# A change to a kernel

A Trainium2 kernel in raw Bass for eight cores. Each change is traced through the code before it is run; then its result is given, and at the end why.

## The inputs

From the reference program:

~~~python
kernel_name = 'mk_seq_preln_d1_jaxref_1024_4bc10d'
def setup_inputs(seed: int = 0):
    np.random.seed(seed)
    _w = jnp.asarray
    def _L0_attn_setup():
        import jax, jax.numpy as jnp
        import numpy as np
        B, T, C = (2, 2048, 1024)
        H, HS = (16, 64)
        key = jax.random.key(seed)
        k1, k2, k3, k4 = jax.random.split(key, 4)
        x = jax.random.normal(k1, (B, T, C), dtype=jnp.float32)
        w_qkv = jax.random.normal(k2, (H, 3 * HS, C), dtype=jnp.float32) * C ** (-0.5)
        w_proj = jax.random.normal(k3, (C, C), dtype=jnp.float32) * C ** (-0.5)
        b_proj = jax.random.normal(k4, (C,), dtype=jnp.float32) * 0.01
        return {'x': x, 'w_qkv': w_qkv, 'w_proj': w_proj, 'b_proj': b_proj}
    _L0_attn_in = _L0_attn_setup()
    def _L0_ffn_setup():
        import jax, jax.numpy as jnp
        import numpy as np
        D_IN, D_HID = (1024, 4096)
        def _ternary(key, shape):
            return jax.random.randint(key, shape, -1, 2).astype(jnp.float32)
        def _tlin(x, w, s):
            return jnp.einsum('bsi,oi->bso', x, w) * s
        key = jax.random.key(seed)
        ks = jax.random.split(key, 12)
        inv = lambda fan: 1.0 / np.sqrt(fan).astype(np.float32)
        return {'x': jax.random.normal(ks[0], (4, 2048, D_IN), dtype=jnp.float32), 'w1_w': _ternary(ks[1], (D_HID, D_IN)), 'w1_s': jax.random.uniform(ks[2], (D_HID,), dtype=jnp.float32) * inv(D_IN), 'w2_w': _ternary(ks[3], (D_HID, D_IN)), 'w2_s': jax.random.uniform(ks[4], (D_HID,), dtype=jnp.float32) * inv(D_IN), 'h1_w': _ternary(ks[5], (D_HID, D_HID)), 'h1_s': jax.random.uniform(ks[6], (D_HID,), dtype=jnp.float32) * inv(D_HID), 'h2_w': _ternary(ks[7], (D_HID, D_HID)), 'h2_s': jax.random.uniform(ks[8], (D_HID,), dtype=jnp.float32) * inv(D_HID), 'w3_w': _ternary(ks[9], (D_IN, D_HID)), 'w3_s': jax.random.uniform(ks[10], (D_IN,), dtype=jnp.float32) * inv(D_HID)}
    _L0_ffn_in = _L0_ffn_setup()
    _d = {
        "L0_attn_x": _L0_attn_in["x"],
        "L0_attn_w_qkv": _L0_attn_in["w_qkv"],
        "L0_attn_w_proj": _L0_attn_in["w_proj"],
        "L0_attn_b_proj": _L0_attn_in["b_proj"],
        "L0_ffn_w1_w": _L0_ffn_in["w1_w"],
        "L0_ffn_w1_s": _L0_ffn_in["w1_s"],
        "L0_ffn_w2_w": _L0_ffn_in["w2_w"],
        "L0_ffn_w2_s": _L0_ffn_in["w2_s"],
        "L0_ffn_h1_w": _L0_ffn_in["h1_w"],
        "L0_ffn_h1_s": _L0_ffn_in["h1_s"],
        "L0_ffn_h2_w": _L0_ffn_in["h2_w"],
        "L0_ffn_h2_s": _L0_ffn_in["h2_s"],
        "L0_ffn_w3_w": _L0_ffn_in["w3_w"],
        "L0_ffn_w3_s": _L0_ffn_in["w3_s"],
    }
    _x0 = _d["L0_attn_x"]
    _d["L0_attn_x"] = jax.random.normal(jax.random.fold_in(jax.random.key(seed), 1), (16, 2048, 1024), dtype=_x0.dtype)
    del _x0
    return _d
~~~

## The kernel

This version passes the check below. Parts that the changes do not touch are left out, as marked.

~~~python
from contextlib import ExitStack
import numpy as np
import concourse.bass as bass
import concourse.mybir as mybir
from concourse.bass_utils import run_bass_kernel_spmd
F32 = mybir.dt.float32
BF16 = mybir.dt.bfloat16
AF = mybir.ActivationFunctionType
ALU = mybir.AluOpType
AX = mybir.AxisListType
# ... lines 11 to 17 stand in the diff
        self.events, self.late, self.norms, self.fill = [], [], [], []
        for i in range(4):
            self.add("ld", 0, i)
        for item in self.prepare(0, NQT):
            self.add(*item)
        second = self.pass_of(1)
        for qc in range(NQC):
            side = []
            if qc + 1 < NQC:
                side += self.prepare(qc + 1, NQT)
            if qc == NQC - 1:
                for c in range(1, NQC):
                    side += self.qk(1, c) + second[c]
                for c in range(NQC):
                    side += self.qk(2, c)
                for tp in range(NQT // 4):
                    side += self.v(1, tp)
            elif qc == NQC - 2:
                side += self.qk(1, 0) + second[0]
            self.weave(0, self.main(qc), [side])
        for g in range(1, G):
            side, lns = [], []
# ... lines 40 to 45 stand in the diff
            if g // 2 + 1 < G // 2:
                half = NQT // 4
                for tp in range(half * (g % 2), half * (g % 2) + half):
                    self.fill.insert(3 * (tp % half) + 2, ("v", g // 2 + 1, tp))
            if g < NHP - 1 and B > 1:
                each = -(-NQT // (NHP - 3))
                tiles = range((g - 1) * each, min(g * each, NQT))
                lns = [("ld", 1, i) for i in tiles]
# ... lines 54 to 64 stand in the diff
            self.value(self.late.pop(0))
        for item in self.norms:
            self.add(*item)
        self.number, self.slot, self.before = {}, {}, {}
        last = {}
        holder, ended = [None, None, None], [0, 0]
        for at, e in enumerate(self.events):
# ... lines 72 to 78 stand in the diff
                ended[k] = len(self.events) if kind == "pj" else at
            elif kind == "res":
                ended[self.slot["pj", e[1], 0]] = at
            elif kind in ("q", "k", "v") and e[3] == 0:
                self.before[e] = holder[2]
                holder[2] = e
        self.total = last
    def add(self, *event):
        kind = event[0]
        self.events.append(event)
        if kind in ("q", "k", "v") and event[3] == 1:
# ... lines 90 to 95 stand in the diff
        return [(qc, h, kt) for h in range(2) for kt in range(4 * qc + 4)]
    def qk(self, g, tt):
        return [(kind, g, tt, c) for kind in ("q", "k") for c in range(2)]
    def v(self, vg, tp):
        return [("v", vg, tp, c) for c in range(2)]
    def first_pass(self, g, qc):
        out = [("s1", g, qt, kc) for qt in range(4 * qc, 4 * qc + 4) for kc in range(qc + 1)]
        return out + [("nm", g, qc)]
    def pass_of(self, g):
# ... lines 105 to 111 stand in the diff
        for i in range(4 * qc, 4 * qc + 4):
            if i + 4 < NQT:
# ... lines 114 to 122 stand in the diff
        done = [0] * len(streams)
        spare = max(0, len(self.fill) - 2 * self.NQC)
        pieces = []
        given = 0
        for n, (qc, h, kt) in enumerate(items):
            self.add("s2", g, qc, h, kt)
            self.late.append((g, qc, h, kt))
            for k, stream in enumerate(streams):
# ... lines 131 to 144 left out
            if len(self.late) > 3:
                last = self.value(self.late.pop(0))
# ... lines 147 to 160 left out
        g, qc, h, kt = item
# ... lines 162 to 169 left out
def build(cfg):
    B, T, C, H, DH, SW = (cfg[k] for k in ("B", "T", "C", "H", "DH", "SW"))
    NCC, NQT, NQC, NHP, TOK, ND = C // 128, T // 128, T // 512, H // 2, B * T, DH // 128
# ... lines 173 to 179 stand in the diff
    def inp(name, shape):
        return dt(name, shape, F32, kind="ExternalInput").ap()
    x_in = inp("x", [TOK, C])
    wqk_in = inp("wqkT", [NHP, 128, NCC * 256])
    wv_in = inp("wvT", [NHP // 2, 128, NCC * 256])
    wproj_in = inp("wprojT", [128, NCC * C])
    bproj_bc = inp("bproj_bc", [128, C])
# ... lines 187 to 192 left out
    ident_in = inp("ident", [128, 128])
    mask_in = inp("mask", [128, 128])
    out_hbm = dt("out", [TOK, C], F32, kind="ExternalOutput").ap()
    x1_hbm = dt("x1_scratch", [TOK, C], F32, kind="Internal").ap()
    oT_hbm = dt("oT_scratch", [NHP, 128, TOK], BF16, kind="Internal").ap()
    xn2_hbm = dt("xn2_scratch", [TOK, C], BF16, kind="Internal").ap()
# ... lines 199 to 206 left out
    def sb(name, n, dtype=BF16):
        a = nc.alloc_sbuf_tensor_at(name, [128, n], dtype, offset=at[0]).ap()
        at[0] = (at[0] + n * (2 if dtype == BF16 else 4) + 31) // 32 * 32
        return a
    ident, mask = sb("ident_s", 128), sb("mask_s", 128)
# ... lines 212 to 215 left out
    w3sv = sb("w3sv", NCC, F32)
    stats = [sb(f"stats{k}", 12, F32) for k in range(2)]
    mv = [sb(f"mv{k}", 2, F32) for k in range(4)]
# ... lines 219 to 225 stand in the diff
    QB = [sb("QB0", T)]
    wqk = [sb(f"wqk{k}", NCC * 256) for k in range(2)]
    wv = [sb(f"wv{k}", NCC * 256) for k in range(2)]
    QB += [sb(f"QB{k}", T) for k in range(1, 3)]
    KA, KB = ([sb(f"{n}{k}", T) for k in range(3)] for n in ("KA", "KB"))
    Vb = [sb(f"V{k}", NQT * 2 * 192) for k in range(2)]
    Pt = [sb(f"Pt{k}", 512) for k in range(8)]
    nmz = [sb(f"nmz{k}", 512) for k in range(2)]
# ... lines 234 to 238 left out
    xa = [sb(f"xa{k}", C, F32) for k in range(4)]
    xn = [sb(f"xn{k}", C) for k in range(2)]
    endA = at[0]
# ... lines 242 to 255 stand in the diff
    yT = [sb(f"yT{k}", SW, F32) for k in range(2)]
# ... lines 257 to 272 stand in the diff
    sps = [spair[:, :512], spair[:, 512:]]
    ops, fillb = opair[:, :512], opair[:, 512:]
    def sem(name):
        return st.enter_context(nc.semaphore(name))
    s_const, s_constf, s_half = sem("const_cast"), sem("const_loaded"), sem("half_set")
    s_zero, s_one = sem("zeros_set"), sem("ones_set")
    s_wqk = [sem(f"wqk_loaded{k}") for k in range(2)]
    s_wv = [sem(f"wv_loaded{k}") for k in range(2)]
    s_cw = {n: sem(f"{n}_cast") for n in ("w12", "h1", "h2", "w3")}
    s_xa = [sem(f"xa_loaded{k}") for k in range(4)]
# ... lines 283 to 288 stand in the diff
    s_nt, s_nr = sem("max_rows"), sem("max_rows_copied")
    s_s2, s_ex, s_av, s_o = sem("scores2"), sem("exp_done"), sem("value_step"), sem("value_done")
    s_n0 = sem("o_copied")
# ... lines 292 to 302 stand in the diff
    s_y, s_ye, s_yt = sem("w3_group"), sem("y_done"), sem("y_transposed")
    s_x2l = [sem(f"x2_loaded{k}") for k in range(2)]
    s_x2, s_out = sem("x2_ready"), sem("out_stored")
    def psum_free(t, event):
        before = plan.before[event]
        if before is None:
            return
        kind = before[0]
        if kind == "s1":
# ... lines 312 to 317 stand in the diff
            t.wait_ge(s_qe, 2 * num["qe", before[1], before[2]])
        elif kind == "k":
            t.wait_ge(s_ke, 2 * num["ke", before[1], before[2]])
        else:
            t.wait_ge(s_ve2, num["ve", before[1], before[2]])
# ... lines 323 to 336 stand in the diff
        p.wait_ge(s_half, 1)
        casts = []
        for n in range(0, ND, 4):
            casts.append(("w12", w12B[n:n + 4].rearrange("a p n -> (a p) n"),
                          w12_in[n:n + 4].rearrange("a p n -> (a p) n")))
        for name, to, of, count in (("h1", h1B, h1_in, ND), ("h2", h2B, h2_in, ND), ("w3", w3B, w3_in, NCC)):
# ... lines 343 to 349 stand in the diff
            if e[0] == "s2" and e[1] > started:
                g = started = e[1]
                if g == G - NHP:
                    p.wait_ge(s_k, num["ke", g - 1, NQC - 1])
                    p.wait_ge(s_v, num["ve", g // 2 - 1, NQT // 2 - 1])
                    p.dma_start(out=wprojS, in_=wproj_in, max_dma_last_dim=8192).then_inc(s_wp, 16)
            elif e[0] == "qe" and e[2] == 0 and 1 <= e[1] < G - 1:
                to = e[1] + 1
                p.wait_ge(s_k, num["ke", to - 2, NQC - 1])
                p.dma_start(out=wqk[to % 2], in_=wqk_in[to % NHP]).then_inc(s_wqk[to % 2], 16)
            elif e[0] == "ve" and e[2] == 0 and 1 <= e[1] < G // 2 - 1:
                to = e[1] + 1
                p.wait_ge(s_v, num["ve", to - 2, NQT // 2 - 1])
                p.dma_start(out=wv[to % 2], in_=wv_in[to % (NHP // 2)]).then_inc(s_wv[to % 2], 16)
            elif e[0] == "zero":
                set_zero(p, e[1])
            if e[0] == "s2" and e[1] > 0 and e[3:] in ((0, 0), (1, 0)) and e[2] >= NQC - 2:
                part = 2 * (e[2] - NQC + 2) + e[3] + 1
                upto = (4 * (e[1] - 1) + part) * early // (4 * (G - 1))
                if upto > given:
                    p.wait_ge(s_ex, num[e] - 4)
                for name, to, of in casts[given:upto]:
                    p.dma_start(out=to, in_=of, max_dma_last_dim=8192).then_inc(s_cw[name], 16)
                given = upto
            elif e[0] == "ln":
                ln_scale(p, e[1] * NQT + e[2])
# ... lines 376 to 382 stand in the diff
            elif e[0] == "pb":
                add_bias(p, e[1])
            elif e[0] == "pa":
                normalise_row(p, e[1])
        for oc in range(ND):
# ... lines 388 to 417 stand in the diff
        p.tensor_scalar(out=vare[n % 2], in0=mv[n % 4][:, 1:2], scalar1=1e-5, scalar2=None,
                        op0=ALU.add).then_inc(s_ve, 1)
        p.wait_ge(s_ve, n + 1)
        if n >= 2:
            p.wait_ge(s_ap, n - 1)
        p.tensor_tensor(out=rstd[n % 2], in0=vare[n % 2], in1=half, op=ALU.pow).then_inc(s_rs, 1)
    def ln_apply(eng, n, src, dst):
        eng.tensor_scalar(out=dst, in0=src, scalar1=mv[n % 4][:, 0:1], scalar2=rstd[n % 2],
                          op0=ALU.subtract, op1=ALU.mult).then_inc(s_ap, 1)
    def scale_out(p, event):
        g, qc = event[1:]
        u = g * NQC + qc
# ... lines 430 to 434 left out
    def sync_program(e):
        started = False
        for ev in plan.events:
            if ev[0] == "ld":
                n = ev[1] * NQT + ev[2]
                if n >= 4:
                    e.wait_ge(s_ap, n - 3)
                e.dma_start(out=xa[n % 4], in_=x_in[n * 128:(n + 1) * 128, :]).then_inc(s_xa[n % 4], 16)
            elif ev[0] == "ln" and not started:
                started = True
# ... lines 445 to 451 stand in the diff
                e.dma_start(out=xnT[b % 2].rearrange("p (cc x) -> p cc x", x=T)[:, :, i * 128:(i + 1) * 128],
                            in_=xn[n % 2], transpose=True).then_inc(s_xt[n % 2], 16)
            elif ev[0] == "n3":
                g, qc = ev[1:3]
                u = g * NQC + qc
                e.wait_ge(s_n3, num[ev])
                e.dma_start(out=oT_hbm[g % NHP][:, g // NHP * T + qc * 512: g // NHP * T + qc * 512 + 512],
                            in_=oT[u % 4]).then_inc(s_ot[u % 4], 16)
            elif ev[0] == "pl":
                q = ev[1]
                if q == 0:
                    e.wait_ge(s_ap, B * NQT)
                    for k in range(4):
                        e.wait_ge(s_ot[k], 16 * ((G - NHP) * NQC // 4))
                load_tile(e, q)
            elif ev[0] == "pa":
                q = ev[1]
                store_x1(e, q)
                e.wait_ge(s_ap, B * NQT + q + 1)
# ... lines 471 to 478 stand in the diff
        for s in range(NSW):
            for n in range(W12N):
                if s == 0 and n == 0:
                    e.wait_ge(s_cw["w12"], 16 * (ND // 4))
                if s == 0 and n == 2:
                    e.wait_ge(s_av, plan.total["av"])
                if n >= 3:
                    e.wait_ge(s_gb, (s * ND + 2 * (n - 2)) * TH)
                elif s > 0:
                    e.wait_ge(s_y, (s * NCC - 2 + n) * TH)
# ... lines 489 to 492 left out
                    for f in range(s * NCC - 3, s * NCC):
                        store_out(e, f)
# ... lines 495 to 513 stand in the diff
                for oc in range(ND):
                    u = layer * ND + oc
                    if u >= 3:
                        e.wait_ge(s_g, (s * 2 * ND + u - 2) * TH)
                    else:
                        e.wait_ge(s_gb, (s * ND + 2 * (W12N - 2 + u)) * TH)
# ... lines 520 to 523 left out
            if s == 0:
                e.wait_ge(s_cw["w3"], 16 * (NCC // 2))
            for oc in range(NCC):
                if oc >= 3:
                    e.wait_ge(s_y, (s * NCC + oc - 2) * TH)
                else:
                    e.wait_ge(s_g, (s * 2 * ND + 2 * ND - 2 + oc) * TH)
# ... lines 531 to 535 left out
                    store_out(e, s * NCC + oc - 3)
        for f in range(NSW * NCC - 3, NSW * NCC):
# ... lines 538 to 571 stand in the diff
            e.dma_start(out=x2v[:, :, k * C // 2:(k + 1) * C // 2],
                        in_=view[:, :, k * C // 2:(k + 1) * C // 2]).then_inc(s_x2l[k], 16)
    def store_out(e, f):
        s, oc = f // NCC, f % NCC
        e.wait_ge(s_x2, f + 1)
        view = out_hbm[s * SW:(s + 1) * SW, :].rearrange("(i p) c -> p i c", p=128)
        e.dma_start(out=view[:, :, oc * 128:(oc + 1) * 128],
                    in_=x2.rearrange("p (i c) -> p i c", c=C)[:, :, oc * 128:(oc + 1) * 128]).then_inc(s_out, 16)
    def proj_qk(t, kind, g, tt, c):
        b = g // NHP
        if c == 0:
            t.wait_ge(s_wqk[g % 2], 16 * (g // 2 + 1))
            ln_ready(t, b, 4 * tt + 3)
            psum_free(t, (kind, g, tt, 0))
        part = 0 if kind == "q" else 1
        for cc in range(c * (NCC // 2), (c + 1) * (NCC // 2)):
            m = t.matmul(fillb, wqk[g % 2][:, cc * 256 + part * 128: cc * 256 + part * 128 + 128],
                         xnT[b % 2][:, cc * T + tt * 512: cc * T + tt * 512 + 512],
                         start=(cc == 0), stop=(cc == NCC - 1))
        if c == 1:
            m.then_inc(s_q if kind == "q" else s_k, 1)
    def proj_v(t, vg, tp, c):
        b = vg * 2 // NHP
        tok = 2 * tp + c
        if c == 0:
            t.wait_ge(s_wv[vg % 2], 16 * (vg // 2 + 1))
            ln_ready(t, b, tok + 1)
            psum_free(t, ("v", vg, tp, 0))
        for cc in range(NCC):
            m = t.matmul(fillb[:, c * 256: c * 256 + 256],
                         xnT[b % 2][:, cc * T + tok * 128: cc * T + tok * 128 + 128],
# ... lines 603 to 608 stand in the diff
        diag = kc == qt // 4
        w = (qt % 4 + 1) * 128 if diag else 512
        t.wait_ge(s_qe, 2 * num["qe", g, qt // 4])
        t.wait_ge(s_ke, 2 * num["ke", g, qt // 4])
        psum_free(t, event)
        pair = ((QB[k3][64:128], KB[k3][64:128]), (QA[k3][0:64], KA[k3][0:64]))
        for i, (q, k) in enumerate(pair):
            m = t.matmul(slot(event)[:, i * 512: i * 512 + w], q[:, qt * 128:(qt + 1) * 128],
                         k[:, kc * 512: kc * 512 + w], start=True, stop=not diag)
        if diag:
            for i in range(2):
                m = t.matmul(slot(event)[:, i * 512 + w - 128: i * 512 + w], ident, mask,
# ... lines 621 to 623 left out
        g, qc = event[1:]
# ... lines 625 to 631 left out
    def scores2(t, event):
        g, qc, h, kt = event[1:]
# ... lines 634 to 643 left out
        if diag:
            m = t.matmul(sps[n % 2][:, :128], mask, ident, start=False, stop=True)
        m.then_inc(s_s2, 1)
    def values(t, event):
        g, qc, h, kt = event[1:]
        n = num["s2", g, qc, h, kt]
        last = kt == 4 * qc + 3
        off = max(0, kt - 4 * qc) * 128
        if kt == 0:
            if g * NQC + qc > 0:
                before = (g, qc - 1) if qc > 0 else (g - 1, NQC - 1)
                emptied = num["n0", g, qc, 0] if h == 1 else num[("n0",) + before + (1,)]
                t.wait_ge(s_n0, emptied)
                t.wait_ge(s_n1, emptied)
            elif h == 1:
# ... lines 659 to 665 stand in the diff
        m = t.matmul(ops[:, off:512], v, Pt[n % 8][:, :512 - off], start=(kt == 0), stop=last)
        m.then_inc(s_av, 1)
# ... lines 668 to 674 stand in the diff
            m.then_inc(s_pj, 1)
    def finish_group(t, f):
        to = spair if f % 2 == 0 else opair
        t.wait_ge(s_ye, (f + 1) * TH)
        if f >= 2:
            t.wait_ge(s_x2, f - 1)
        for i in range(NTC):
            m = t.transpose(to[:, i * 128:(i + 1) * 128], yT[f % 2][:, i * 128:(i + 1) * 128], identf)
# ... lines 683 to 685 left out
    def tensor_program(t):
        t.wait_ge(s_const, 32)
        for e in plan.events:
            if e[0] in ("q", "k"):
# ... lines 690 to 695 stand in the diff
                max_rows(t, e)
            elif e[0] == "s2":
# ... lines 698 to 700 left out
            elif e[0] == "pj":
                q, c = e[1:]
# ... lines 703 to 715 stand in the diff
                t.wait_ge(s_wf[nw % 3], 16 * (nw // 3 + 1))
                for o in range(2):
                    oc = 2 * n + o
# ... lines 719 to 725 stand in the diff
                                    t.wait_ge(s_si, (u - 1) * TH + th + 1)
                                else:
                                    t.wait_ge(s_hm, (u - 1) * TH + th + 1)
                            if oc == 0 and s > 0:
                                t.wait_ge(s_ye, s * NCC * TH)
                            for cc in range(NCC):
                                w = o * 2 * NCC * 128 + part * NCC * 128 + cc * 128
                                m = t.matmul(fb(2 * part + th), wf[nw % 3][:, w:w + 128],
                                             xln2[:, cc * SW + th * 512: cc * SW + th * 512 + 512],
                                             start=(cc == 0), stop=(cc == NCC - 1))
# ... lines 736 to 743 stand in the diff
                            for c in range(4):
                                proj_piece(t, spair, q, c)
# ... lines 746 to 748 left out
            for layer in range(2):
                src = hT if layer == 0 else gT
                for oc in range(ND):
                    u = (s * 2 + layer) * ND + oc
                    t.wait_ge(s_wf[nw % 3], 16 * (nw // 3 + 1))
                    if oc == 0:
                        if layer == 0:
                            t.wait_ge(s_hm, (s + 1) * ND * TH)
                        else:
                            t.wait_ge(s_ge, u * TH)
                    for th in range(TH):
                        if oc >= 2:
                            t.wait_ge(s_ge, (u - 2) * TH + th + 1)
# ... lines 762 to 765 left out
                        m.then_inc(s_g, 1)
                    nw += 1
            t.wait_ge(s_ge, (s + 1) * 2 * ND * TH)
            for oc in range(NCC):
                u = s * NCC + oc
                t.wait_ge(s_wf[nw % 3], 16 * (nw // 3 + 1))
                for th in range(TH):
                    if oc >= 2:
                        t.wait_ge(s_ye, (u - 2) * TH + th + 1)
# ... lines 775 to 783 left out
    def ln_stats(v, n, src):
# ... lines 785 to 788 left out
        if n >= 4:
            v.wait_ge(s_ap, n - 3)
        v.bn_aggr(mv[n % 4], stats[n % 2][:, :6 * NST]).then_inc(s_mv, 1)
    def part_max(v, event):
        g, qt, kc = event[1:]
        qc, j = qt // 4, qt % 4
        w = (j + 1) * 128 if kc == qc else 512
        pm = pmax[(g * NQC + qc) % 2]
        v.wait_ge(s_s1, num[event])
# ... lines 798 to 800 left out
    def row_max(v, event):
        g, qc = event[1:]
# ... lines 803 to 805 left out
        v.wait_ge(s_mx, num["s1", g, 4 * qc + 3, qc])
# ... lines 807 to 811 left out
        step, g, qc, h = event
# ... lines 813 to 826 left out
    def set_ones(v, k):
        v.wait_ge(s_zero, k + 1)
        v.memset(KA[k][64:65], 1.0)
        v.memset(KB[k][0:1], 1.0).then_inc(s_one, 1)
    def vector_program(v):
        for k in range(2):
            v.memset(Vb[k].rearrange("p (a x) -> p a x", x=192)[:, :, 64:128], 1.0).then_inc(s_one, 1)
        for e in plan.events:
            if e[0] == "ln":
                n = e[1] * NQT + e[2]
                v.wait_ge(s_xa[n % 4], 16 * (n // 4 + 1))
                ln_stats(v, n, xa[n % 4])
            elif e[0] == "la" and e[1] == 0:
# ... lines 840 to 846 stand in the diff
            elif e[0] == "s1":
                part_max(v, e)
# ... lines 849 to 852 left out
            elif e[0] == "res":
                residual(v, e[1], slot(("pj", e[1], 0)))
        for s in range(NSW):
            for oc in range(ND):
                for th in range(TH):
                    n = (s * ND + oc) * TH + th
                    if n == 0 or n == (ND - 4) * TH:
                        v.wait_ge(s_n3, G * NQC)
                        for k in range(4):
                            v.wait_ge(s_ot[k], 16 * (G * NQC // 4))
# ... lines 863 to 868 left out
                if s == 0:
                    for q in tiles_after(oc):
# ... lines 871 to 876 left out
    def final_add(v, f):
        s, oc = f // NCC, f % NCC
        v.wait_ge(s_yt, f + 1)
        v.wait_ge(s_x2l[oc // (NCC // 2)], 16 * (s + 1))
        cols = x2.rearrange("p (i c) -> p i c", c=C)[:, :, oc * 128:(oc + 1) * 128]
        v.tensor_tensor(out=cols, in0=(spair if f % 2 == 0 else opair).rearrange("p (i c) -> p i c", c=128)[:, :NTC],
                        in1=cols, op=ALU.add).then_inc(s_x2, 1)
# ... lines 884 to 891 stand in the diff
        ln_stats(v, B * NQT + q, x1(q))
    def scalar_program(a):
        for e in plan.events:
            if e[0] == "qe":
                g, tt = e[1:]
                a.wait_ge(s_q, num[e])
                if g >= 3:
                    a.wait_ge(s_s2, num["s2", g - 3, NQC - 1, 1, NQT - 1])
# ... lines 900 to 903 left out
            elif e[0] == "ke":
                g, tt = e[1:]
                a.wait_ge(s_k, num[e])
                if g < 3:
# ... lines 908 to 913 stand in the diff
                dst = Vb[vg % 2].rearrange("p (a h d) -> p a h d", h=3, d=64)[:, 4 * tp:4 * tp + 4, 0:3:2, :]
                a.wait_ge(s_v, num[e])
                if vg >= 2:
                    a.wait_ge(s_av, num["av", 2 * vg - 3, NQC - 1, 1, NQT - 1])
                a.copy(dst, src).then_inc(s_ve2, 1)
            elif e[0] == "nr":
                g, qc = e[1:]
                src = slot(("nt", g, qc))
                a.wait_ge(s_nt, num[e])
                a.copy(QB[g % 3][0:1, qc * 512:(qc + 1) * 512], src[0:1, 0:512]).then_inc(s_nr, 1)
                a.copy(QA[g % 3][64:65, qc * 512:(qc + 1) * 512], src[64:65, 0:512]).then_inc(s_nr, 1)
            elif e[0] == "n0":
# ... lines 926 to 931 left out
                a.copy(oc_[u % 2][o], ops[o]).then_inc(s_n0, 1)
# ... lines 933 to 941 left out
        a.wait_ge(s_av, plan.total["av"])
        for s in range(NSW):
            for oc in range(ND):
                for th in range(TH):
                    n = (s * ND + oc) * TH + th
                    a.wait_ge(s_ga, n + 1)
                    if n >= TH:
                        a.wait_ge(s_hm, n - TH + 1)
                    a.activation(out=silu[:, th * 512:(th + 1) * 512], in_=fb(th), func=AF.Silu,
                                 scale=w1sv[:, oc:oc + 1]).then_inc(s_si, 1)
            for layer in range(2):
                dst, scale = (gT, h1sv) if layer == 0 else (hT, h2sv)
                for oc in range(ND):
                    for th in range(TH):
                        n = ((s * 2 + layer) * ND + oc) * TH + th
                        a.wait_ge(s_g, n + 1)
# ... lines 958 to 965 stand in the diff
                                     in_=fb((oc % 2) * 2 + th), func=AF.Gelu,
                                     scale=scale[:, oc:oc + 1]).then_inc(s_ge, 1)
            for oc in range(NCC):
                for th in range(TH):
                    n = (s * NCC + oc) * TH + th
                    a.wait_ge(s_y, n + 1)
                    if n // TH >= 2:
                        a.wait_ge(s_yt, n // TH - 1)
# ... lines 974 to 982 left out
def make_inputs(cfg, full_inputs):
    B, T, C, H, DH = (cfg[k] for k in ("B", "T", "C", "H", "DH"))
    NCC, NHP, ND = C // 128, H // 2, DH // 128
# ... lines 986 to 994 left out
    ident = np.eye(128, dtype=np.float32)
# ... lines 996 to 1000 left out
    common = dict(
        ident=ident, mask=np.triu(np.ones((128, 128), dtype=np.float32), k=1) * -1.0e9,
# ... lines 1003 to 1016 left out
def kernel(L0_attn_x, L0_attn_w_qkv, L0_attn_w_proj, L0_attn_b_proj,
# ... lines 1018 to 1034 left out
    B, T, C = cfg["B"], cfg["T"], cfg["C"]
    outs = [r["out"].reshape(B, T, C) for r in res.results]
    return np.concatenate(outs, axis=0)
~~~

## The check

Each version is built for the chip and then run in the instruction-level simulator with its race detector on. The run must end, and the outputs must be finite and agree with the reference within bounds. A version can fail by a data race, a semaphore race, a deadlock, NaN or inf, wrong values, a read of memory that it has not written, or a refusal by the build. The simulator fills memory that was never written with NaN and refuses most reads of bytes that still belong to an earlier tile. The race detector takes semaphore waits and drains, with what follows from them, as order. Queue order serves between TensorE's matmuls and transposes, except in the row-tile case below; on another engine it does not order a compute instruction's write after an earlier compute instruction's read, whatever the distance. It also counts as data races, when nothing orders them, two engines on one PSUM bank and 32-partition quadrant, reads included; two matmuls from different row tiles of one tiling mode into one bank and quadrant; and two Pool instructions in which different Q7 cores both read or both write the same 16 partitions, the cores being counted from each operand's start partition. A wait on an engine's compute instruction covers its earlier compute instructions. Most reads of SBUF or PSUM bytes last written under another tensor's name are refused, padding included.

## Change 1, to the kernel above

~~~diff
--- before.py
+++ after.py
@@ -11,7 +11,7 @@
 def real_cfg():
     return dict(B=2, T=2048, C=1024, H=16, DH=4096, SW=1024)
 class Plan:
-    def __init__(self, B, T, NHP, NTC):
+    def __init__(self, B, T, NHP, NTC, dist):
         NQT, self.NQC = T // 128, T // 512
         NQC = self.NQC
         G = B * NHP
@@ -40,6 +40,9 @@
             if g + 1 < G:
                 for part in self.pass_of(g + 1):
                     side += part
+                side.insert(4, ("nt", g, NQC - 1))
+            else:
+                side = [None] * 4 + [("nt", g, NQC - 1)] + [None] * 40
             if g + 2 < G:
                 for tt in range(NQC):
                     self.fill += [("q", g + 2, tt), ("k", g + 2, tt)]
@@ -54,11 +57,14 @@
                 for i in tiles:
                     lns += [("ln", 1, i), ("la", 1, i)]
             late = []
-            if g >= G - NHP:
-                each = NTC // NHP
-                for i in range((g - G + NHP) * each, (g - G + NHP + 1) * each):
-                    late += [("pl", i), ("pb", i)] + [("pj", i, c) for c in range(4)] + [("pa", i)]
-                late = [None] * len(late) + late
+            tiles = dist(g)
+            if tiles:
+                late = [("pl", i) for i in tiles[:2]] + [None] * (20 if len(tiles) == 1 else 4)
+                for i in tiles:
+                    late += [("pb", i)] + [("pj", i, c) for c in range(4)]
+                    if i + 2 in tiles:
+                        late.append(("pl", i + 2))
+                    late += [("pa", i)]
             items = [x for qc in range(NQC) for x in self.main(qc)]
             self.weave(g, items, [side, lns, late])
         while self.late:
@@ -72,7 +78,7 @@
             kind = e[0]
             n = last[kind] = last.get(kind, 0) + 1
             self.number[e] = n
-            if kind in ("s1", "nt") or (kind == "pj" and e[2] == 0):
+            if kind in ("s1", "nt", "tr") or (kind == "pj" and e[2] == 0):
                 k = 0 if ended[0] <= ended[1] else 1
                 self.slot[e], self.before[e] = k, holder[k]
                 holder[k] = e
@@ -90,6 +96,8 @@
             self.events.append((kind + "e",) + event[1:3])
         if kind == "nt":
             self.events.append(("nr",) + event[1:])
+        if kind == "tr":
+            self.events.append(("te", event[1]))
         if kind == "pj" and event[2] == 3:
             self.events.append(("res", event[1]))
     def main(self, qc):
@@ -105,7 +113,6 @@
         parts = [self.first_pass(g, qc) for qc in range(self.NQC)]
         for qc in range(self.NQC - 1):
             parts[qc + 1].insert(4, ("nt", g, qc))
-        parts[-1].append(("nt", g, self.NQC - 1))
         return parts
     def prepare(self, qc, NQT):
         out = []
@@ -114,9 +121,10 @@
                 out.append(("ld", 0, i + 4))
             out.append(("ln", 0, i))
             if i > 4 * qc:
-                out.append(("la", 0, i - 1))
-        out.append(("la", 0, 4 * qc + 3))
-        out += [("zero", k) for k in ((0, 1), (2,))[qc]] if qc < 2 else []
+                out += [("la", 0, i - 1), ("tr", i - 1)]
+        out += [("la", 0, 4 * qc + 3), ("tr", 4 * qc + 3)]
+        if qc < 3:
+            out.append(("zero", qc))
         return (out + self.qk(0, qc) + self.v(0, 2 * qc) + self.v(0, 2 * qc + 1) + self.first_pass(0, qc)
                 + [("nt", 0, qc)])
     def weave(self, g, items, streams):
@@ -173,7 +181,14 @@
     G, NSW = B * NHP, TOK // SW
     NTC, TH = SW // 128, SW // 512
     NST, NOH = C // 512, C // 512
-    plan = Plan(B, T, NHP, SW // 128)
+    NA = NQT
+    def dist(g):
+        if g == G - 1:
+            return range(NTC, NA)
+        if g == G - 2:
+            return range(4, NTC)
+        return range(g - G + 6, g - G + 7) if g >= G - 6 else range(0)
+    plan = Plan(B, T, NHP, NTC, dist)
     num = plan.number
     nc = bass.Bass("TRN2", target_bir_lowering=False)
     dt = nc.dram_tensor
@@ -219,7 +234,7 @@
     vare = [sb(f"vare{k}", 1, F32) for k in range(2)]
     rstd = [sb(f"rstd{k}", 1, F32) for k in range(2)]
     bbc = sb("bbc", C, F32)
-    oTl = [sb(f"oTl{k}", NHP * 128) for k in range(2)]
+    oTl = [sb(f"oTl{k}", NHP * 128) for k in range(3)]
     phase0 = at[0]
     xnT = [sb(f"xnT{b}", NCC * T) for b in range(2)]
     QA = [sb(f"QA{k}", T) for k in range(3)]
@@ -242,14 +257,14 @@
     at[0] = phase0
     xln2 = sb("xln2", NCC * SW)
     g0 = at[0]
-    gT = sb("gT", max(ND * SW, NCC * C + 6 * C + 4 * C, 4 * SW + 2 * NTC * C))
+    gT = sb("gT", max(ND * SW, NCC * C + 6 * C + 6 * C, 4 * SW + 2 * NTC * C))
     wf = [sb(f"wf{k}", max(ND * 128, 4 * NCC * 128)) for k in range(3)]
     silu = sb("silu", SW)
     hT = sb("hT", ND * SW)
     endF = at[0]
     at[0] = g0
     wprojS = sb("wprojS", NCC * C)
-    xb2 = [sb(f"xb{k}", C, F32) for k in range(2)]
+    xb2 = [sb(f"xb{k}", C, F32) for k in range(3)]
     x12 = [sb(f"x1{k}", C, F32) for k in range(2)]
     xn22 = [sb(f"xn2{k}", C) for k in range(2)]
     at[0] = g0
@@ -257,16 +272,16 @@
     x2 = sb("x2", NTC * C, F32)
     assert max(endA, endF, at[0]) <= nc.sbuf_usable_end, (endA, endF, at[0], nc.sbuf_usable_end)
     W12N, NT = ND // 2, TOK // 128
-    PER = -(-(NT - NTC) // max(1, ND - 8))
+    PER = -(-(NT - NA) // max(1, ND - 8))
     def xb(q):
-        return xa[q % 2] if q < NTC else xb2[q % 2]
+        return xa[q % 2] if q < NA else xb2[(q - NA) % 3]
     def x1(q):
-        return xa[2 + q % 2] if q < NTC else x12[q % 2]
+        return xa[2 + q % 2] if q < NA else x12[q % 2]
     def xn2(q):
-        return xn[q % 2] if q < NTC else xn22[q % 2]
+        return xn[q % 2] if q < NA else xn22[q % 2]
     def tiles_after(oc):
-        first = NTC + (oc - 2) * PER
-        return range(max(NTC, first), min(max(NTC, first + PER), NT)) if oc >= 2 else range(0)
+        first = NA + (oc - 2) * PER
+        return range(first, min(first + PER, NT)) if oc >= 2 else range(0)
     ring = [st.enter_context(nc.psum_tensor(f"ring{k}", [128, 1024], F32)).ap() for k in range(2)]
     spair = st.enter_context(nc.psum_tensor("spair", [128, 1024], F32)).ap()
     opair = st.enter_context(nc.psum_tensor("opair", [128, 1024], F32)).ap()
@@ -283,6 +298,7 @@
     s_st, s_mv = sem("ln_stats"), sem("ln_mean_var")
     s_ve, s_rs, s_ap = sem("ln_var_eps"), sem("ln_rstd"), sem("ln_applied")
     s_xt = [sem(f"xnT_written{k}") for k in range(2)]
+    s_tr, s_te = sem("xn_transposed"), sem("xnT_copied")
     s_q, s_k, s_v = sem("q_chunk"), sem("k_chunk"), sem("v_pair")
     s_qe, s_ke, s_ve2 = sem("q_copied"), sem("k_copied"), sem("v_copied")
     s_s1, s_mx, s_nm = sem("scores1"), sem("part_max"), sem("row_max")
@@ -292,11 +308,14 @@
     s_n1, s_rc, s_n2, s_n3 = sem("l_transposed"), sem("l_recip"), sem("r_transposed"), sem("o_normalised")
     s_ot = [sem(f"oT_stored{k}") for k in range(4)]
     s_xb, s_bb = [sem(f"xb_loaded{k}") for k in range(2)], sem("xb_biased")
-    s_ol, s_wp = [sem(f"oT_loaded{k}") for k in range(2)], sem("wproj_cast")
+    s_ol, s_wp = [sem(f"oT_loaded{k}") for k in range(3)], sem("wproj_cast")
+    s_xb2 = [sem(f"xb_late_loaded{k}") for k in range(3)]
     s_pj, s_x1 = sem("proj_tile"), sem("x1_ready")
     s_x1s = [sem(f"x1_stored{k}") for k in range(2)]
     s_xs = [sem(f"xn2_stored{k}") for k in range(2)]
-    s_xt2 = sem("xln2_written")
+    s_x1p = [sem(f"x1_late_stored{k}") for k in range(2)]
+    s_xsp = [sem(f"xn2_late_stored{k}") for k in range(2)]
+    s_xt2 = [sem(f"xln2_written{k}") for k in range(2)]
     s_wf = [sem(f"wf_loaded{k}") for k in range(3)]
     s_ga, s_gb, s_si, s_hm = sem("w1_group"), sem("w2_group"), sem("silu_done"), sem("h_done")
     s_g, s_ge = sem("h12_group"), sem("h12_gelu")
@@ -312,6 +331,8 @@
             t.wait_ge(s_mx, num[before])
         elif kind == "nt":
             t.wait_ge(s_nr, 2 * num["nr", before[1], before[2]])
+        elif kind == "tr":
+            t.wait_ge(s_te, before[1] + 1)
         elif kind == "pj":
             t.wait_ge(s_x1, before[1] + 1)
         elif kind == "q":
@@ -323,14 +344,17 @@
     def slot(event):
         return ring[plan.slot[event]]
     def ln_ready(t, b, last):
-        n = b * NQT + last + 1
+        if b == 0:
+            t.wait_ge(s_te, last + 1)
+            return
+        n = (b - 1) * NQT + last + 1
         t.wait_ge(s_xt[0], 16 * ((n + 1) // 2))
         t.wait_ge(s_xt[1], 16 * (n // 2))
     def pool_program(p):
+        p.dma_start(out=ident, in_=ident_in).then_inc(s_const, 16)
         p.dma_start(out=wqk[0], in_=wqk_in[0]).then_inc(s_wqk[0], 16)
+        p.dma_start(out=mask, in_=mask_in).then_inc(s_const, 16)
         p.dma_start(out=wv[0], in_=wv_in[0]).then_inc(s_wv[0], 16)
-        p.dma_start(out=ident, in_=ident_in).then_inc(s_const, 16)
-        p.dma_start(out=mask, in_=mask_in).then_inc(s_const, 16)
         p.dma_start(out=wqk[1], in_=wqk_in[1]).then_inc(s_wqk[1], 16)
         p.dma_start(out=wv[1], in_=wv_in[1]).then_inc(s_wv[1], 16)
         p.memset(half, -0.5).then_inc(s_half, 1)
@@ -343,7 +367,7 @@
             for n in range(0, count, 2):
                 casts.append((name, to[n:n + 2].rearrange("a p n -> (a p) n"),
                               of[n:n + 2].rearrange("a p n -> (a p) n")))
-        early = ND // 4 + ND // 2 + ND // 4
+        early = len(casts)
         started = -1
         given = 0
         for e in plan.events:
@@ -376,7 +400,10 @@
             elif e[0] == "la" and e[1] > 0:
                 n = e[1] * NQT + e[2]
                 p.wait_ge(s_rs, n + 1)
-                p.wait_ge(s_xt[n % 2], 16 * (n // 2))
+                if n < NQT + 2:
+                    p.wait_ge(s_tr, NQT)
+                else:
+                    p.wait_ge(s_xt[n % 2], 16 * ((n - NQT) // 2))
                 ln_apply(p, n, xa[n % 4], xn[n % 2])
             elif e[0] == "n3":
                 scale_out(p, e)
@@ -388,30 +415,40 @@
             for q in tiles_after(oc):
                 add_bias(p, q)
                 normalise_row(p, q)
-        for k, (name, to, of) in enumerate(casts[given:]):
-            p.wait_ge(s_g, TH * (2 * k + 1))
-            p.dma_start(out=to, in_=of, max_dma_last_dim=8192).then_inc(s_cw[name], 16)
+                p.wait_ge(s_x1, q + 1)
+                p.dma_start(out=x1_hbm[q * 128:(q + 1) * 128, :], in_=x1(q)).then_inc(s_x1p[q % 2], 16)
+                p.wait_ge(s_ap, B * NQT + q + 1)
+                p.dma_start(out=xn2_hbm[q * 128:(q + 1) * 128, :], in_=xn2(q)).then_inc(s_xsp[q % 2], 16)
+        for k in range(2):
+            p.wait_ge(s_x1p[k], 16 * ((NT - NA) // 2))
+            p.wait_ge(s_xsp[k], 16 * ((NT - NA) // 2))
     def set_zero(p, k):
         p.memset(QA[k], 0.0)
         p.memset(QB[k], 0.0)
         p.memset(KA[k], 0.0)
-        if k < 2:
-            p.memset(nmz[k], 0.0)
+        if k == 0:
+            p.memset(nmz[0], 0.0)
+            p.memset(nmz[1], 0.0)
         p.memset(KB[k], 0.0).then_inc(s_zero, 1)
     def add_bias(p, q):
         p.wait_ge(s_constf, 16 * 7)
-        p.wait_ge(s_xb[q % 2], 16 * (q // 2 + 1))
+        if q < NA:
+            p.wait_ge(s_xb[q % 2], 16 * (q // 2 + 1))
+        else:
+            p.wait_ge(s_xb2[(q - NA) % 3], 16 * ((q - NA) // 3 + 1))
         p.tensor_tensor(out=xb(q), in0=xb(q), in1=bbc, op=ALU.add).then_inc(s_bb, 1)
     def normalise_row(p, q):
         n = B * NQT + q
         ln_scale(p, n)
         p.wait_ge(s_rs, n + 1)
-        if q == 0 or q == 1:
-            p.wait_ge(s_xt[q % 2], 16 * (B * NQT // 2))
-        elif q < NTC:
-            p.wait_ge(s_xt2, 16 * (q - 1))
-        elif q >= NTC + 2:
+        if q < 2:
+            p.wait_ge(s_xt[q % 2], 16 * ((B - 1) * NQT // 2))
+        elif q < NTC + 2:
+            p.wait_ge(s_xt2[q % 2], 16 * (q // 2))
+        elif q < NA:
             p.wait_ge(s_xs[q % 2], 16 * ((q - NTC) // 2))
+        elif q >= NA + 2:
+            p.wait_ge(s_xsp[q % 2], 16 * ((q - NA) // 2))
         ln_apply(p, n, x1(q), xn2(q))
     def ln_scale(p, n):
         p.wait_ge(s_mv, n + 1)
@@ -445,7 +482,7 @@
                 for dst, src in ((identf, ident_in), (w1sv, w1s), (w2sv, w2s), (h1sv, h1s), (h2sv, h2s),
                                  (w3sv, w3s), (bbc, bproj_bc)):
                     e.dma_start(out=dst, in_=src).then_inc(s_constf, 16)
-            elif ev[0] == "la":
+            elif ev[0] == "la" and ev[1] > 0:
                 b, i = ev[1:]
                 n = b * NQT + i
                 e.wait_ge(s_ap, n + 1)
@@ -471,8 +508,11 @@
                 if q == 0:
                     e.wait_ge(s_v, num["ve", (G - NHP) // 2 - 1, NQT // 2 - 1])
                     e.wait_ge(s_k, num["ke", G - NHP - 1, NQC - 1])
-                e.dma_start(out=xln2.rearrange("p (cc x) -> p cc x", x=SW)[:, :, q * 128:(q + 1) * 128],
-                            in_=xn2(q), transpose=True).then_inc(s_xt2, 16)
+                if q < NTC:
+                    e.dma_start(out=xln2.rearrange("p (cc x) -> p cc x", x=SW)[:, :, q * 128:(q + 1) * 128],
+                                in_=xn2(q), transpose=True).then_inc(s_xt2[q % 2], 16)
+                else:
+                    e.dma_start(out=xn2_hbm[q * 128:(q + 1) * 128, :], in_=xn2(q)).then_inc(s_xs[q % 2], 16)
         nw = 0
         e.wait_ge(s_k, plan.total["ke"])
         e.wait_ge(s_v, plan.total["ve"])
@@ -495,19 +535,14 @@
                 if s == 0 and n == 2:
                     for k in range(4):
                         e.wait_ge(s_ot[k], 16 * (G * NQC // 4))
-                    e.wait_ge(s_pj, NTC)
-                    load_tile(e, NTC)
-                    load_tile(e, NTC + 1)
-                    for q in tiles_after(2):
-                        prelude_tile(e, q)
-                if s == 0 and n >= 2:
-                    for oc in (2 * n - 1, 2 * n):
-                        if oc > 2:
-                            for q in tiles_after(oc):
-                                prelude_tile(e, q)
+                    for q in range(NA, NA + 3):
+                        load_tile(e, q)
+                if s == 0 and n >= 3:
+                    for q in range(NA + 2 * n - 3, min(NA + 2 * n - 1, NT)):
+                        load_tile(e, q)
             if s == 0:
-                for q in tiles_after(ND - 1):
-                    prelude_tile(e, q)
+                for q in range(NA + 2 * W12N - 3, NT):
+                    load_tile(e, q)
             for layer, (name, src) in enumerate((("h1", h1B), ("h2", h2B))):
                 if s == 0:
                     e.wait_ge(s_cw[name], 16 * (ND // 2))
@@ -538,34 +573,39 @@
             store_out(e, f)
         e.wait_ge(s_out, 16 * NSW * NCC)
     def load_tile(e, q):
-        if q >= 2:
-            e.wait_ge(s_pj, q - 1)
+        if q >= 3:
+            e.wait_ge(s_pj, q - 2)
+        if 2 <= q < NA:
             e.wait_ge(s_x1, q - 1)
-        e.dma_start(out=oTl[q % 2].rearrange("p (h x) -> p h x", x=128),
-                    in_=oT_hbm[:, :, q * 128:(q + 1) * 128].rearrange("h p x -> p h x")).then_inc(s_ol[q % 2], 16)
-        e.dma_start(out=xb(q), in_=x_in[q * 128:(q + 1) * 128, :]).then_inc(s_xb[q % 2], 16)
+        elif q >= NA + 3:
+            e.wait_ge(s_x1, q - 2)
+        e.dma_start(out=oTl[q % 3].rearrange("p (h x) -> p h x", x=128),
+                    in_=oT_hbm[:, :, q * 128:(q + 1) * 128].rearrange("h p x -> p h x")).then_inc(s_ol[q % 3], 16)
+        e.dma_start(out=xb(q), in_=x_in[q * 128:(q + 1) * 128, :]).then_inc(
+            s_xb[q % 2] if q < NA else s_xb2[(q - NA) % 3], 16)
     def store_x1(e, q):
         e.wait_ge(s_x1, q + 1)
         e.dma_start(out=x1_hbm[q * 128:(q + 1) * 128, :], in_=x1(q)).then_inc(s_x1s[q % 2], 16)
-    def prelude_tile(e, q):
-        store_x1(e, q)
-        if q + 2 < NT:
-            load_tile(e, q + 2)
-        e.wait_ge(s_ap, B * NQT + q + 1)
-        e.dma_start(out=xn2_hbm[q * 128:(q + 1) * 128, :], in_=xn2(q)).then_inc(s_xs[q % 2], 16)
     def load_xln2(e, s):
         e.wait_ge(s_gb, s * ND * TH)
-        last = (s + 1) * NTC - NTC
+        last = (s + 1) * NTC
         for k in range(2):
-            e.wait_ge(s_xs[k], 16 * (last // 2))
+            if last <= NA:
+                e.wait_ge(s_xs[k], 16 * ((last - NTC) // 2))
+            else:
+                e.wait_ge(s_xsp[k], 16 * ((last - NA) // 2))
         for i in range(NTC):
             q = s * NTC + i
             e.dma_start(out=xln2.rearrange("p (cc x) -> p cc x", x=SW)[:, :, i * 128:(i + 1) * 128],
-                        in_=xn2_hbm[q * 128:(q + 1) * 128, :], transpose=True).then_inc(s_xt2, 16)
+                        in_=xn2_hbm[q * 128:(q + 1) * 128, :], transpose=True).then_inc(s_xt2[q % 2], 16)
     def load_x2(e, s):
         e.wait_ge(s_g, (s + 1) * 2 * ND * TH)
+        last = (s + 1) * NTC
         for k in range(2):
-            e.wait_ge(s_x1s[k], 16 * ((s + 1) * NTC // 2))
+            if last <= NA:
+                e.wait_ge(s_x1s[k], 16 * (last // 2))
+            else:
+                e.wait_ge(s_x1p[k], 16 * ((last - NA) // 2))
         view = x1_hbm[s * SW:(s + 1) * SW, :].rearrange("(i p) c -> p i c", p=128)
         x2v = x2.rearrange("p (i c) -> p i c", c=C)
         for k in range(2):
@@ -603,6 +643,14 @@
                          wv[vg % 2][:, cc * 256:(cc + 1) * 256], start=(cc == 0), stop=(cc == NCC - 1))
         if c == 1:
             m.then_inc(s_v, 1)
+    def turn_rows(t, event):
+        i = event[1]
+        t.wait_ge(s_ap, i + 1)
+        psum_free(t, event)
+        to = slot(event).bitcast(BF16)
+        for cc in range(NCC):
+            m = t.transpose(to[:, cc * 128:(cc + 1) * 128], xn[i % 2][:, cc * 128:(cc + 1) * 128], ident)
+        m.then_inc(s_tr, 1)
     def scores1(t, event):
         g, qt, kc = event[1:]
         k3 = g % 3
@@ -659,7 +707,7 @@
                 t.wait_ge(s_n0, 1)
                 t.wait_ge(s_n1, 1)
             if g % 2 == 0 and qc == 0 and h == 0:
-                t.wait_ge(s_one, 5)
+                t.wait_ge(s_one, 2)
             t.wait_ge(s_ve2, num["ve", g // 2, 2 * qc + 1])
         t.wait_ge(s_ex, n)
         v = Vb[g // 2 % 2][:, (kt * 2 + g % 2) * 192 + 64 * h:(kt * 2 + g % 2) * 192 + 64 * h + 128]
@@ -668,7 +716,7 @@
     def proj_piece(t, to, q, c):
         oh, half = c // 2, c % 2
         for cc in range(half * (NCC // 2), (half + 1) * (NCC // 2)):
-            m = t.matmul(to[:, oh * 512:(oh + 1) * 512], oTl[q % 2][:, cc * 128:(cc + 1) * 128],
+            m = t.matmul(to[:, oh * 512:(oh + 1) * 512], oTl[q % 3][:, cc * 128:(cc + 1) * 128],
                          wprojS[:, cc * C + oh * 512: cc * C + oh * 512 + 512],
                          start=(cc == 0), stop=(cc == NCC - 1))
         if c == 3:
@@ -690,6 +738,8 @@
                 proj_qk(t, *e)
             elif e[0] == "v":
                 proj_v(t, *e[1:])
+            elif e[0] == "tr":
+                turn_rows(t, e)
             elif e[0] == "s1":
                 scores1(t, e)
             elif e[0] == "nt":
@@ -703,13 +753,12 @@
                 if c == 0:
                     if q == 0:
                         t.wait_ge(s_wp, 16)
-                    t.wait_ge(s_ol[q % 2], 16 * (q // 2 + 1))
+                    t.wait_ge(s_ol[q % 3], 16 * (q // 3 + 1))
                     psum_free(t, e)
                 proj_piece(t, slot(("pj", q, 0)), q, c)
         t.wait_ge(s_mx, plan.total["s1"])
         t.wait_ge(s_nr, 2 * plan.total["nr"])
-        t.wait_ge(s_x1, NTC)
-        t.wait_ge(s_xt2, 16 * NTC)
+        t.wait_ge(s_x1, NA)
         nw = 0
         for s in range(NSW):
             for n in range(W12N):
@@ -719,7 +768,8 @@
                     u = s * ND + oc
                     for th in range(TH):
                         if oc == 0 and th == 0:
-                            t.wait_ge(s_xt2, 16 * (s + 1) * NTC)
+                            for k in range(2):
+                                t.wait_ge(s_xt2[k], 16 * ((s + 1) * NTC // 2))
                         for part in range(2):
                             if u > 0:
                                 if part == 0:
@@ -736,8 +786,8 @@
                             m.then_inc(s_ga if part == 0 else s_gb, 1)
                     if s == 0:
                         for q in tiles_after(oc):
-                            t.wait_ge(s_ol[q % 2], 16 * (q // 2 + 1))
-                            if q == NTC:
+                            t.wait_ge(s_ol[q % 3], 16 * (q // 3 + 1))
+                            if q == NA:
                                 t.wait_ge(s_ex, plan.total["s2"])
                             else:
                                 t.wait_ge(s_x1, q)
@@ -840,7 +890,7 @@
                 n = e[2]
                 v.wait_ge(s_rs, n + 1)
                 if n >= 2:
-                    v.wait_ge(s_xt[n % 2], 16 * (n // 2))
+                    v.wait_ge(s_tr, n - 1)
                 ln_apply(v, n, xa[n % 4], xn[n % 2])
             elif e[0] == "zero":
                 set_ones(v, e[1])
@@ -884,8 +934,11 @@
     def residual(v, q, src):
         v.wait_ge(s_pj, q + 1)
         v.wait_ge(s_bb, q + 1)
+        if 2 <= q < NA:
+            v.wait_ge(s_x1s[q % 2], 16 * (q // 2))
+        elif q >= NA + 2:
+            v.wait_ge(s_x1p[q % 2], 16 * ((q - NA) // 2))
         if q >= 2:
-            v.wait_ge(s_x1s[q % 2], 16 * (q // 2))
             v.wait_ge(s_ap, B * NQT + q - 1)
         v.tensor_tensor(out=x1(q), in0=src[:, :C], in1=xb(q), op=ALU.add).then_inc(s_x1, 1)
         v.wait_ge(s_x1, q + 1)
@@ -908,6 +961,11 @@
                     a.wait_ge(s_one, 3 + g)
                 a.copy(KA[g % 3][0:64, tt * 512:(tt + 1) * 512], fillb[0:64]).then_inc(s_ke, 1)
                 a.copy(KB[g % 3][64:128, tt * 512:(tt + 1) * 512], fillb[64:128]).then_inc(s_ke, 1)
+            elif e[0] == "te":
+                i = e[1]
+                a.wait_ge(s_tr, i + 1)
+                a.copy(xnT[0].rearrange("p (cc x) -> p cc x", x=T)[:, :, i * 128:(i + 1) * 128],
+                       slot(("tr", i)).bitcast(BF16)[:, :C].rearrange("p (cc x) -> p cc x", x=128)).then_inc(s_te, 1)
             elif e[0] == "ve":
                 vg, tp = e[1:]
                 src = fillb.rearrange("p (a h d) -> p a h d", h=2, d=64)
@@ -958,8 +1016,8 @@
                         if n % (2 * ND * TH) == 0:
                             a.wait_ge(s_ap, B * NQT + NT)
                             for k in range(2):
-                                a.wait_ge(s_x1s[k], 16 * (NT // 2))
-                                a.wait_ge(s_xs[k], 16 * ((NT - NTC) // 2))
+                                a.wait_ge(s_x1p[k], 16 * ((NT - NA) // 2))
+                                a.wait_ge(s_xsp[k], 16 * ((NT - NA) // 2))
                             a.wait_ge(s_yt, s * NCC)
                             a.wait_ge(s_out, 16 * s * NCC)
                         a.activation(out=dst[:, oc * SW + th * 512: oc * SW + th * 512 + 512],
~~~

### Trace

**Step 1, the hunks in order.**
- `Plan` takes `dist`.
- The last `nt` of each group from 1 on moves from `pass_of` to index 4 of `side`.
- `late` is rebuilt from `dist(g)`.
- A `tr` event joins the ring slots and emits `te`.
- `prepare` adds `tr` and emits one `zero` for each of the first three chunks.
- `NA = NQT`; `oTl` and `xb2` go to three slots; `xb`, `x1`, `xn2` and `tiles_after` switch at `NA`.
- New semaphores: `s_tr`, `s_te`, `s_xb2`, `s_x1p`, `s_xsp`, two `s_xt2`, three `s_ol`.
- `psum_free` and `ln_ready` learn `te`.
- Pool: DMA order, `early = len(casts)`, new late stores, `set_zero` and the `normalise_row` waits.
- Sync: `la` only for batch 1, new tile loads, `load_tile`, `load_xln2`, `load_x2`.
- Tensor: `turn_rows`, `s_one` 2, `q % 3`, `s_x1` NA.
- Vector: `s_tr`, residual waits. Scalar: `te`, `s_x1p`/`s_xsp`.

**Step 2, numbers.** NCC=8, NQT=16, NQC=4, NHP=8, G=16, ND=32, NTC=8, NT=32, NA=16, PER=1. `dist` gives tiles 0, 1, 2, 3 to g=10..13, 4..7 to g=14 and 8..15 to g=15: each once, ascending. `tiles_after(2)` is 16, `tiles_after(17)` is 31, later ones are empty.

**Step 3, is the PE transpose legal and placed right?** The slot is [128,1024] fp32, so 2048 bf16 after `bitcast(BF16)`. Eight outputs of 128 bf16 fill 2048 bytes, exactly one bank. The Trainium skill's PSUM page says 2-byte transposes write pairs into aligned words; runs of 128 from even starts land properly, and ScalarE may read any dtype there. Output `[channel, token]` goes to `xnT[0]` viewed as `(cc x)`, the layout that the DMA transpose gave. `ident` is covered by `t.wait_ge(s_const, 32)`, the total of both DMAs.

**Step 4, does the ring bank collide?** A later holder meets `t.wait_ge(s_te, before[1] + 1)`. A `tr` after an `s1` waits `s_mx`, after an `nt` waits `s_nr`. `te` follows `tr` in index order 0..15, so the count names the tile. No two engines share the bank unordered.

**Step 5, xn reuse in batch 0.** Vector n=2 waits `s_tr` ≥ 1, n=15 waits ≥ 14: tile n-2 is turned, and the increment sits on its last transpose. Pool n=16 and 17 wait `s_tr` ≥ 16; n=18 waits `s_xt[0]` ≥ 16, the DMA of n=16. Pool's first `s_ap` increment thereby follows Vector's sixteenth, so the two incrementing engines stay ordered. `ln_ready` for b=1, last=3 asks 32 and 32; last=15 asks 128 and 128, which is all eight DMAs on each.

**Step 6, can the moved `nt` arrive too late?** In `side` it sits after four `s1` and before `nm(g+1,0)`. The buffer `nmz[1]` is rewritten by `nm(g+1,1)`, later in the list. A group has 8+16+24+32=80 items, with qc=3 from item 48; the fifth of about 48 side entries falls near item 8. In g=15 the 45-entry padded list does the same. The exact weaving lines and some lines of `row_max` are left out. The sequence of `nt` events itself keeps its order.

**Step 7, zeros and ones.** `zero 0` now clears both `nmz`; `set_ones(0)` waits `s_zero` ≥ 1, which covers the earlier Pool memsets. `values` waits `s_one` ≥ 2, both `Vb` memsets. Keeping 5 would have asked for zeros of later chunks; 2 suffices, as `ke` itself waits `3 + g`. `zero 1` comes in `prepare(1)` and `zero 2` in `prepare(2)`, while `qk(1,0)` comes at qc=2 and `qk(2,·)` at qc=3. The `qe` lines for g<3 are partly left out.

**Step 8, tiles 0..15 through sync, Pool, Tensor and Vector.** `load_tile(3)` waits `s_pj` ≥ 1, freeing `oTl[0]`; `s_x1` ≥ 2 frees `xa[1]`. Tile 6 waits `s_pj` ≥ 4 and `s_x1` ≥ 5; `("pl", 6)` stands after `pj(4,3)` and its `res`. Tile 15 waits `s_x1` ≥ 14 after `res(13)`. Tensor waits `s_ol[q % 3]` at 16*(q//3+1). Each wait points to an earlier event, so the queues form no cycle.
`normalise_row`: q=0 and 1 wait `s_xt` 128; q=2 waits `s_xt2[0]` 16; q=9 waits `s_xt2[1]` 64; q=10 waits `s_xs[0]` 16, tile 8's store; q=15 waits `s_xs[1]` 48, tile 13's. All match.

**Step 9, tiles 16..31.** At n=2 sync loads 16, 17, 18; n=3 gives 19, 20; n=9 gives 31; later ranges are empty. Load 19 waits `s_pj` ≥ 17 and `s_x1` ≥ 17, so tile 16 has left `oTl[1]` and `xb2[0]`. Could sync stall a weight load that Tensor needs first? Tile 16 comes after oc=2, tile 17 after oc=3, while wf for oc 4..7 is guarded only by `s_gb` of oc 0..1 and stands ahead of load 21; no cycle appears.
`xb2`, `x12`, `xn22` lie on `xnT1`; the first loads follow the total `s_k` and `s_v` waits, and Pool and Vector inherit this through `s_xb2` and `s_bb`. Residual 18 waits `s_x1p[0]` 16; normalise 18 waits `s_xsp[0]` 16.

**Step 10, are Pool's DMA stores ordered?** Issue order alone gives nothing, but `p.wait_ge(s_x1, q + 1)` and `p.wait_ge(s_ap, B * NQT + q + 1)` precede them. Eight stores per parity give 128, the value Scalar and Pool's ending ask. `load_xln2`: s=1 asks `s_xs` 64 (tiles 8..15), s=2 asks `s_xsp` 64, s=3 asks 128. `load_x2`: 64 and 128 on `s_x1s`, then 64 and 128 on `s_x1p`.

**Step 11, removed waits.** Scalar no longer waits `s_x1s`/`s_xs` before writing gT. Those stores read `xa[2..3]` and `xn`. Relative to phase0, gT spans 16 to 80 KiB and hT 106 to 170 KiB; the printed phase-A buffers alone reach 162 KiB before `xa`, so `xa[2]` starts at 170 KiB or beyond. hT may touch only `xa[0]` and `xa[1]`, whose last readers are covered by Tensor's `s_x1` ≥ 16. The dropped `s_xt2` wait returns at oc=0: 64 on each parity.

**Step 12, casts and space.** There are 8+16+16+4=44 casts; the final `upto` is 60*44//60=44, so every `s_cw` total is reached. `gT` keeps 32768 elements; `oTl` adds 2 KiB, and the phase-A total cannot be formed, as some of its lines are left out.

**Step 13, weighing.** No printed line leaves a fault. The riskiest new access is `te`'s read of a ring bank that `s1` then reuses; `t.wait_ge(s_te, before[1] + 1)` closes it. Remaining doubt rests on the left-out zero waits and the SBUF total. The forecast is a pass.

Verdict before the run: it passes the check (chance of passing: 77 in 100).

### Result

The version passed the check.

## Why change 1 passed

A near version read memory that it had not written, or went out of bounds:

~~~text
RuntimeError: Attempt to read data for sbuf tensor nmz1_95 (id: 59) accessed memory that's partially uninitialized
~~~

From that version to this one:

~~~diff
--- before.py
+++ after.py
@@ -427,6 +427,7 @@
         p.memset(QB[k], 0.0)
         p.memset(KA[k], 0.0)
-        if k < 2:
-            p.memset(nmz[k], 0.0)
+        if k == 0:
+            p.memset(nmz[0], 0.0)
+            p.memset(nmz[1], 0.0)
         p.memset(KB[k], 0.0).then_inc(s_zero, 1)
     def add_bias(p, q):
@@ -707,5 +708,5 @@
                 t.wait_ge(s_n1, 1)
             if g % 2 == 0 and qc == 0 and h == 0:
-                t.wait_ge(s_one, 5)
+                t.wait_ge(s_one, 2)
             t.wait_ge(s_ve2, num["ve", g // 2, 2 * qc + 1])
         t.wait_ge(s_ex, n)
~~~

The easiest place to break was the first clearing of `nmz`. The old `prepare(0)` emitted `zero` 0 and 1, so both buffers were cleared before its closing `("nt", 0, 0)`. The change emits `("zero", qc)`, one for each of the first three chunks, so `zero` 1 moves to `prepare(1)`. With `if k < 2: p.memset(nmz[k], 0.0)` kept, the clear of `nmz[1]` no longer stands before `nt(0,0)`.

The near version's message names `nmz1`, "partially uninitialized". The reader is likely `nt(0,0)`; its lines are left out. Vector runs `set_ones(1)`, which waits for `s_zero` at 2, before `nm(0,1)`, so a first read at `nt(0,1)` would have found the buffer cleared.

Here `if k == 0:` clears both buffers, ahead of the `KB[k]` memset that raises `s_zero`. Vector's `v.wait_ge(s_zero, k + 1)` then covers them before `nm(0,0)`. The deciding rule is the check's: memory never written must as a rule not be read.

The second differing line, `s_one` 5, would next have closed a cycle (not run). `values` would need `set_ones(2)`. That stands behind Vector's `v.wait_ge(s_tr, n - 1)` for tiles whose transposes Tensor issues after that `values`. In the earlier kernel `zero` 2 stood in `prepare(1)`, which left no such cycle. The value 2 counts only the `Vb` memsets.

On a chip. No chip run of this version is shown, and a pass in the simulator leaves that open.

The trace in hindsight. The forecast was right. Step 7 decided it: "`zero 0` now clears both `nmz`" and "Keeping 5 would have asked for zeros of later chunks" name both lines in which the near version differs. The printed code corrects one remark in Step 9: the `wf` load for oc 4 and 5 (n=2) waits for the `s_av` total, and only that for oc 6 and 7 (n=3) waits for `s_gb` of oc 0..1. Its finding of no cycle stands. Step 6 rested on left-out lines: its "`nmz[1]` is rewritten by `nm(g+1,1)`" assumes that chunk 1 uses `nmz[1]`, and the near version's message makes that doubtful, since `nmz1` was likely read by chunk 0's `nt`. Its order still holds, because index 4 of `side` also precedes `nm(g+1,0)`. The pass settles, for the simulator, the doubts about the left-out zero waits, the weaving and the SBUF total. Step 13 ranked `te` as riskiest without tying the buffers to `nt(0,0)`.

To carry over. When one-time clears are spread over later chunks, check for each buffer the first event that reads it, and check every constant semaphore count that included those clears for a wait that now needs work behind it.
